# Final layernorm-and-residual stage: four slots instead of two, normalisation moved from VectorE to ScalarE, and a staggered VectorE loop

A Trainium2 kernel in raw Bass, reviewed for correctness before it was run.

## The reference

~~~python
import numpy as np
import jax
import jax.numpy as jnp
def _softmax(x, axis=-1):
    return jax.nn.softmax(x, axis=axis)
def _gelu(x):
    return jax.nn.gelu(x, approximate=True)
def _silu(x):
    return jax.nn.silu(x)
def _sigmoid(x):
    return jax.nn.sigmoid(x)
def _layernorm(x, axis=-1, eps=1e-05):
    m = jnp.mean(x, axis=axis, keepdims=True)
    v = jnp.var(x, axis=axis, keepdims=True)
    return (x - m) / jnp.sqrt(v + eps)
def _scatter_add(tgt, idx, src, axis=0):
    return tgt.at[idx].add(src)
def _segment_sum(src, seg, n):
    return jax.ops.segment_sum(src, seg, n)
kernel_name = 'mk_sandwich_d1_jaxref_r4_e3824c'
def setup_inputs(seed: int=0):
    np.random.seed(seed)
    _w = jnp.asarray
    def _L0_attn_setup():
        import jax, jax.numpy as jnp
        import numpy as np
        import math
        D_MODEL = 512
        NUM_HEAD = 16
        HEAD_DIM = D_MODEL // NUM_HEAD
        def _trunc_normal(key, shape, std):
            return jax.random.truncated_normal(key, -3.0, 3.0, shape, dtype=jnp.float32) * std
        key = jax.random.key(seed)
        kx, kp, ko = jax.random.split(key, 3)
        b, s = (4, 512)
        x = jax.random.normal(kx, (b, s, D_MODEL), dtype=jnp.float32)
        sigma_p = math.sqrt(2.0 / (D_MODEL + 3 * D_MODEL))
        w_project = _trunc_normal(kp, (3 * D_MODEL, D_MODEL), sigma_p)
        sigma_o = math.sqrt(2.0 / (D_MODEL + D_MODEL))
        w_out = _trunc_normal(ko, (D_MODEL, D_MODEL), sigma_o)
        return {'x': x, 'w_project': w_project, 'w_out': w_out}
    _L0_attn_in = _L0_attn_setup()
    def _L0_ffn_setup():
        import jax, jax.numpy as jnp
        import numpy as np
        E, K, H, F = (64, 6, 512, 192)
        G, KG = (8, 4)
        SHARED_F = 192
        SCALE = 2.5
        T = 2 * 256
        CAP = 2 * (T * K // E)
        def _grouped_topk(logits, bias):
            scores = jax.nn.sigmoid(logits.astype(jnp.float32))
            scores_b = scores + bias[None, :]
            gs = scores_b.reshape(-1, G, E // G)
            group_scores = jnp.sum(jax.lax.top_k(gs, 2)[0], axis=-1)
            gidx = jax.lax.top_k(group_scores, KG)[1]
            rows = jnp.arange(group_scores.shape[0])[:, None]
            group_mask = jnp.zeros_like(group_scores).at[rows, gidx].set(1.0)
            score_mask = jnp.repeat(group_mask, E // G, axis=-1) > 0
            tmp = jnp.where(score_mask, scores_b, -jnp.inf)
            topk_ids = jax.lax.top_k(tmp, K)[1]
            topk_w = jnp.take_along_axis(scores, topk_ids, axis=-1)
            topk_w = topk_w / jnp.sum(topk_w, axis=-1, keepdims=True)
            return (topk_w * SCALE, topk_ids)
        def _routed_moe(x, topk_w, topk_ids, w_gate, w_up, w_down):
            Tn = x.shape[0]
            flat_e = topk_ids.reshape(-1)
            order = jnp.argsort(flat_e)
            se = flat_e[order]
            pos = jnp.arange(Tn * K) - jnp.searchsorted(se, se, side='left')
            tok = order // K
            valid = pos < CAP
            slot = jnp.where(valid, pos, CAP)
            buf = jnp.zeros((E, CAP + 1, H), x.dtype).at[se, slot].set(x[tok])[:, :CAP]
            h = jax.nn.silu(jnp.einsum('ech,ehf->ecf', buf, w_gate)) * jnp.einsum('ech,ehf->ecf', buf, w_up)
            out = jnp.einsum('ecf,efh->ech', h, w_down)
            gathered = out[se, jnp.minimum(pos, CAP - 1)] * valid.astype(x.dtype)[:, None]
            w = topk_w.reshape(-1)[order].astype(x.dtype)[:, None]
            return jax.ops.segment_sum(gathered * w, tok, num_segments=Tn)
        key = jax.random.key(seed)
        ks = jax.random.split(key, 9)
        s = 0.02
        return dict(hidden_states=jax.random.normal(ks[0], (2, 256, H), jnp.float32), gate_w=jax.random.normal(ks[1], (H, E), jnp.float32) * s, bias=jax.random.normal(ks[2], (E,), jnp.float32) * s, w_gate=jax.random.normal(ks[3], (E, H, F), jnp.float32) * s, w_up=jax.random.normal(ks[4], (E, H, F), jnp.float32) * s, w_down=jax.random.normal(ks[5], (E, F, H), jnp.float32) * s, ws_gate=jax.random.normal(ks[6], (H, SHARED_F), jnp.float32) * s, ws_up=jax.random.normal(ks[7], (H, SHARED_F), jnp.float32) * s, ws_down=jax.random.normal(ks[8], (SHARED_F, H), jnp.float32) * s)
    _L0_ffn_in = _L0_ffn_setup()
    _d = {'L0_attn_x': _L0_attn_in['x'], 'L0_attn_w_project': _L0_attn_in['w_project'], 'L0_attn_w_out': _L0_attn_in['w_out'], 'L0_ffn_gate_w': _L0_ffn_in['gate_w'], 'L0_ffn_bias': _L0_ffn_in['bias'], 'L0_ffn_w_gate': _L0_ffn_in['w_gate'], 'L0_ffn_w_up': _L0_ffn_in['w_up'], 'L0_ffn_w_down': _L0_ffn_in['w_down'], 'L0_ffn_ws_gate': _L0_ffn_in['ws_gate'], 'L0_ffn_ws_up': _L0_ffn_in['ws_up'], 'L0_ffn_ws_down': _L0_ffn_in['ws_down']}
    _x0 = _d['L0_attn_x']
    _d['L0_attn_x'] = jax.random.normal(jax.random.fold_in(jax.random.key(seed), 1), (8, 1024, 512), dtype=_x0.dtype)
    del _x0
    return _d
def reference(L0_attn_x, L0_attn_w_project, L0_attn_w_out, L0_ffn_gate_w, L0_ffn_bias, L0_ffn_w_gate, L0_ffn_w_up, L0_ffn_w_down, L0_ffn_ws_gate, L0_ffn_ws_up, L0_ffn_ws_down):
    def _L0_attn_ref(x, w_project, w_out):
        import jax, jax.numpy as jnp
        import numpy as np
        import math
        D_MODEL = 512
        NUM_HEAD = 16
        HEAD_DIM = D_MODEL // NUM_HEAD
        def _trunc_normal(key, shape, std):
            return jax.random.truncated_normal(key, -3.0, 3.0, shape, dtype=jnp.float32) * std
        b, s, d = x.shape
        qkv = jnp.einsum('bsd,od->bso', x, w_project)
        qkv = qkv.reshape(b, s, 3, NUM_HEAD, HEAD_DIM)
        qkv = jnp.transpose(qkv, (2, 0, 3, 1, 4))
        q, k, v = (qkv[0], qkv[1], qkv[2])
        att = jnp.einsum('bhqd,bhkd->bhqk', q, k) / math.sqrt(HEAD_DIM)
        causal = jnp.triu(jnp.ones((s, s), dtype=bool), k=1)
        att = jnp.where(causal[None, None, :, :], jnp.float32(-1000000000.0), att)
        att = jax.nn.softmax(att, axis=-1)
        out = jnp.einsum('bhqk,bhkd->bhqd', att, v)
        out = jnp.transpose(out, (0, 2, 1, 3)).reshape(b, s, d)
        return jnp.einsum('bsd,od->bso', out, w_out)
    def _L0_ffn_ref(hidden_states, gate_w, bias, w_gate, w_up, w_down, ws_gate, ws_up, ws_down):
        import jax, jax.numpy as jnp
        import numpy as np
        E, K, H, F = (64, 6, 512, 192)
        G, KG = (8, 4)
        SHARED_F = 192
        SCALE = 2.5
        T = 2 * 256
        CAP = 2 * (T * K // E)
        def _grouped_topk(logits, bias):
            scores = jax.nn.sigmoid(logits.astype(jnp.float32))
            scores_b = scores + bias[None, :]
            gs = scores_b.reshape(-1, G, E // G)
            group_scores = jnp.sum(jax.lax.top_k(gs, 2)[0], axis=-1)
            gidx = jax.lax.top_k(group_scores, KG)[1]
            rows = jnp.arange(group_scores.shape[0])[:, None]
            group_mask = jnp.zeros_like(group_scores).at[rows, gidx].set(1.0)
            score_mask = jnp.repeat(group_mask, E // G, axis=-1) > 0
            tmp = jnp.where(score_mask, scores_b, -jnp.inf)
            topk_ids = jax.lax.top_k(tmp, K)[1]
            topk_w = jnp.take_along_axis(scores, topk_ids, axis=-1)
            topk_w = topk_w / jnp.sum(topk_w, axis=-1, keepdims=True)
            return (topk_w * SCALE, topk_ids)
        def _routed_moe(x, topk_w, topk_ids, w_gate, w_up, w_down):
            Tn = x.shape[0]
            flat_e = topk_ids.reshape(-1)
            order = jnp.argsort(flat_e)
            se = flat_e[order]
            pos = jnp.arange(Tn * K) - jnp.searchsorted(se, se, side='left')
            tok = order // K
            valid = pos < CAP
            slot = jnp.where(valid, pos, CAP)
            buf = jnp.zeros((E, CAP + 1, H), x.dtype).at[se, slot].set(x[tok])[:, :CAP]
            h = jax.nn.silu(jnp.einsum('ech,ehf->ecf', buf, w_gate)) * jnp.einsum('ech,ehf->ecf', buf, w_up)
            out = jnp.einsum('ecf,efh->ech', h, w_down)
            gathered = out[se, jnp.minimum(pos, CAP - 1)] * valid.astype(x.dtype)[:, None]
            w = topk_w.reshape(-1)[order].astype(x.dtype)[:, None]
            return jax.ops.segment_sum(gathered * w, tok, num_segments=Tn)
        orig_shape = hidden_states.shape
        x = hidden_states.reshape(-1, H)
        router_logits = x @ gate_w
        topk_w, topk_ids = _grouped_topk(router_logits, bias)
        y = _routed_moe(x, topk_w, topk_ids, w_gate, w_up, w_down)
        shared = jax.nn.silu(x @ ws_gate) * (x @ ws_up) @ ws_down
        return (y + shared).reshape(orig_shape)
    x = L0_attn_x
    x = x + _layernorm(_L0_attn_ref(_layernorm(x, axis=-1), L0_attn_w_project, L0_attn_w_out), axis=-1)
    x = x + _layernorm(_L0_ffn_ref(_layernorm(x, axis=-1), L0_ffn_gate_w, L0_ffn_bias, L0_ffn_w_gate, L0_ffn_w_up, L0_ffn_w_down, L0_ffn_ws_gate, L0_ffn_ws_up, L0_ffn_ws_down), axis=-1)
    return x
_drawn_inputs = setup_inputs
def setup_inputs(seed=0):
    import zlib
    import numpy as np
    out = dict(_drawn_inputs(seed))
    spreads = {}
    factors = {}
    for name, (base, spread) in spreads.items():
        noise = np.random.default_rng([zlib.crc32(name.encode()), seed]).standard_normal(out[name].shape)
        drawn = base * np.exp(spread * noise) if base else spread * noise
        out[name] = jnp.asarray(drawn.astype(out[name].dtype))
    for name, factor in factors.items():
        out[name] = (out[name] * factor).astype(out[name].dtype)
    return out
~~~

## The kernel before

This version passed the check below.

Parts that the change does not touch are left out, as marked.

~~~python
from contextlib import ExitStack
import concourse.bass as bass
from concourse import mybir
P = 128
F32 = mybir.dt.float32
F16 = mybir.dt.float16
BF16 = mybir.dt.bfloat16
U32 = mybir.dt.uint32
ALU = mybir.AluOpType
ACT = mybir.ActivationFunctionType
AX_X = mybir.AxisListType.X
S_X = 16.0
S_W = 64.0
S_QK = 4.0
S_V = 16.0
S_P = 1024.0
S_H = 64.0
M_HI = 4096.0
BIG = 1.0e30
NO_SLOT = 1.0e6
def sandwich_kernel(nc, x, w_qkv_t, w_out_t, gate_w, bias, w_gate, w_up, w_down, ws_gate, ws_up, ws_down, out):
    NB, SEQ, D = x.shape
    NT = SEQ // P
    C = D // P
    NH = 16
    DH = D // NH
    E = gate_w.shape[1]
    FF = w_gate.shape[2]
    FR = FF - P
    K = 6
    G, KG = 8, 4
    ROUTE_SCALE = 2.5
    CAP = 2 * (512 * K // E)
    TOK = NB * SEQ
    XW = D + E
    HPC = P // DH
    EPS = 1e-5
    FW = 2 * FF + E
    VC = 2 * DH + 2
    HALF = SEQ // 2
    HT = HALF // P
    SM_SCALE = float(DH) ** -0.5 / (S_QK * S_QK)
    LN_SP = 6.931471805599453
    GROUPS = []
# ... lines 45 to 47 left out
    NG = len(GROUPS)
# ... lines 49 to 58 left out
    xw_d = nc.dram_tensor("xw_rows", (TOK + P, XW), F32, kind="Internal").ap()
    x1_d = nc.dram_tensor("x_after_attention", (TOK, D), F32, kind="Internal").ap()
    y_d = nc.dram_tensor("ffn_rows", (TOK + P, D), F32, kind="Internal").ap()
    slot_d = nc.dram_tensor("token_of_slot", (CAP * E, 1), U32, kind="Internal").ap()
    outf = out.rearrange("b s d -> (b s) d")
    xf = x.rearrange("b s d -> (b s) d")
    with ExitStack() as ctx:
        def sb(name, cols, dt=F32, parts=P):
            return ctx.enter_context(nc.sbuf_tensor(name, [parts, cols], dt))
        def sem(name):
            return ctx.enter_context(nc.semaphore(name))
        def view(region, off, cols, dt=F32):
            words = cols * (4 if dt in (F32, U32) else 2) // 4
            ap = region[:, off:off + words]
# ... lines 73 to 108 left out
        orec = sb("orec", HT)[:, :].rearrange("p (i o) -> p i o", o=1)
        stats = sb("stats", NT * 6)[:, :].rearrange("p (t s) -> p t s", t=NT)
        mv = sb("mv", NT * 2)[:, :].rearrange("p (t s) -> p t s", t=NT)
        ve = sb("ve", NT)
# ... lines 113 to 116 left out
        rs2 = sb("rs2", 4)
        oT = view(pt, 0, 2 * 2 * D, F16).rearrange("p (n l s) -> p n l s", n=2, l=2)
        x2T = view(pt, 1024, 2 * 2 * D, F16).rearrange("p (n l s) -> p n l s", n=2, l=2)
        gex = view(pt, 2048, FF + E)
        grc = view(pt, 2304, FF)
        hid = view(pt, 2496, FF)
        hT = view(pt, 2688, 2 * 2 * P, F16).rearrange("p (l c s) -> p l c s", l=2, c=2)
        ysh = view(pt, 2944, 2 * D).rearrange("p (n d) -> p n d", n=2)
        def rt(k, n=NT * E):
            return view(stage, k * NT * E, n)
        sc = rt(0).rearrange("p (t e) -> p t e", t=NT)
        scb = rt(1).rearrange("p (t e) -> p t e", t=NT)
# ... lines 129 to 132 left out
        neg = rt(6).rearrange("p (t e) -> p t e", t=NT)
        sel_b = view(stage, 7 * NT * E, NT * E, BF16).rearrange("p (t e) -> p t e", t=NT)
        before_b = view(stage, 7 * NT * E + NT * E // 2, NT * E, BF16).rearrange("p (t e) -> p t e", t=NT)
        gpad = sb("gpad", NT * 2 * G)[:, :].rearrange("p (t g) -> p t g", t=NT)
        gout = sb("gout", NT * 2 * G)[:, :].rearrange("p (t g) -> p t g", t=NT)
# ... lines 138 to 145 left out
        PS = ctx.enter_context(nc.psum_tensor("PS", [P, 8 * 512], F32))
# ... lines 147 to 203 left out
        ff_exp = sem("ff_exp")
        h_step = sem("h_step")
        h_ready = sem("h_ready")
        th_psum = sem("th_psum")
        ht_hi = sem("ht_hi")
        ht_lo = sem("ht_lo")
        dn_psum = sem("dn_psum")
        y_sb = sem("y_sb")
        y_out = [sem("y_out0"), sem("y_out1")]
        r_step = sem("r_step")
        r_carry = sem("r_carry")
        sel_ready = sem("sel_ready")
        pos_psum = sem("pos_psum")
        wgt_ready = sem("wgt_ready")
        wgt_out = sem("wgt_out")
        slot_ready = sem("slot_ready")
        tok_ready = sem("tok_ready")
        slot_put = sem("slot_put")
        R = 4
        U = 8
        AHEAD = R - 1
        wup = view(stack, 0, R * 2 * C * FF).rearrange("p (n k c f) -> p n k c f", n=R, k=2, c=C)
        wdo = view(stack, R * 2 * C * FF, R * 2 * D).rearrange("p (n k d) -> p n k d", n=R, k=2)
        xg = view(xt_reg, 0, R * XW).rearrange("p (n d) -> p n d", n=R)
        xgT = view(xt_reg, R * XW, 2 * C * CAP).rearrange("p (n c s) -> p n c s", n=2, c=C)
        exg = view(xt_reg, R * XW + 2 * C * CAP, 2 * CAP).rearrange("p (k s) -> p k s", k=2)
        exh = view(xt_reg, R * XW + 2 * C * CAP + 2 * CAP, 2 * 2 * CAP).rearrange("p (n k s) -> p n k s", n=2, k=2)
        oe = view(xr_reg, 0, 2 * D).rearrange("p (n d) -> p n d", n=2)
        slots = view(xr_reg, 2 * D, E, U32)
        slot_c = view(xr_reg, 2 * D + E, U, U32)
        idx_in = sem("idx_in")
        w_in = [sem(f"w_in{n}") for n in range(R)]
        idx_c = sem("idx_c")
        xg_in = [sem(f"xg_in{n}") for n in range(R)]
        xgt_psum = sem("xgt_psum")
        xgt_sb = sem("xgt_sb")
        up_psum = sem("up_psum")
        e_exp = sem("e_exp")
        e_step = sem("e_step")
        e_hid = sem("e_hid")
        eo_psum = sem("eo_psum")
        oe_ready = sem("oe_ready")
        oe_free = sem("oe_free")
        added = sem("added")
        all_added = sem("all_added")
        FT = 4
        fy = view(stack, 0, 2 * FT * D).rearrange("p (n t d) -> p n t d", n=2, t=FT)
        fx = view(stack, 2 * FT * D, 2 * FT * D).rearrange("p (n t d) -> p n t d", n=2, t=FT)
        f_st = sb("f_st", 2 * FT * 6)[:, :].rearrange("p (n t s) -> p n t s", n=2, t=FT)
        f_mv = sb("f_mv", 2 * FT * 2)[:, :].rearrange("p (n t s) -> p n t s", n=2, t=FT)
        f_ve = sb("f_ve", 2 * FT)[:, :].rearrange("p (n t) -> p n t", n=2)
        f_rs = sb("f_rs", 2 * FT)[:, :].rearrange("p (n t) -> p n t", n=2)
        f_in = [sem("f_in0"), sem("f_in1")]
        f_stat = sem("f_stat")
        f_var = sem("f_var")
        f_eps = sem("f_eps")
        f_rstd = sem("f_rstd")
        f_norm = sem("f_norm")
        f_sum = sem("f_sum")
        f_out = [sem("f_out0"), sem("f_out1")]
        NF = TOK // (FT * P)
        def experts_sync(sp):
            sp.wait_ge(slot_put, NB * 16 * NT * K)
            sp.dma_start(slots[0:CAP, :], slot_d.rearrange("(s e) o -> s (e o)", e=E)).then_inc(idx_in, 16)
            with sp.Fori(0, E // R) as e0_turn:
                e0 = e0_turn * R
                for n in range(R):
                    sp.wait_ge(eo_psum, e0 + n + 1)
                    ups = lambda w: w[bass.ds(e0 + n, 1), :, :].rearrange("o (p c) f -> (o p) c f", c=C)
                    sp.dma_start(wup[:, n, 0, :, :], ups(w_gate)).then_inc(w_in[n], 16)
                    sp.dma_start(wup[:, n, 1, :, :], ups(w_up)).then_inc(w_in[n], 16)
                    down = w_down[bass.ds(e0 + n, 1), :, :].rearrange("o f d -> (o f) d")
                    sp.dma_start(wdo[:, n, 0, :], down[0:P, :]).then_inc(w_in[n], 16)
                    sp.dma_start(wdo[0:FR, n, 1, :], down[P:FF, :]).then_inc(w_in[n], 16)
            sp.wait_ge(all_added, 1)
            def final(i, n):
                rows = lambda d: d[bass.ds(i * (FT * P) + n * (FT * P), FT * P), :].rearrange("(t p) d -> p t d", p=P)
                sp.dma_start(fy[:, n, :, :], rows(y_d)).then_inc(f_in[n], 16)
                sp.dma_start(fx[:, n, :, :], rows(x1_d)).then_inc(f_in[n], 16)
            def store(i, n):
                sp.wait_ge(f_sum, i + n + 1)
                dst = outf[bass.ds(i * (FT * P) + n * (FT * P), FT * P), :].rearrange("(t p) d -> p t d", p=P)
                sp.dma_start(dst, fy[:, n, :, :]).then_inc(f_out[n], 16)
            final(0, 0)
            final(0, 1)
            with sp.Fori(0, (NF - 2) // 2) as i_turn:
                i = i_turn * 2
                for n in range(2):
                    store(i, n)
                    sp.wait_ge(f_out[n], i * 8 + 16)
                    final(i + 2, n)
            for n in range(2):
                store(NF - 2, n)
            for n in range(2):
                sp.wait_ge(f_out[n], 16 * NF // 2)
        def experts_pool(pool):
            g = nc.gpsimd
            def gather(e, n):
                g.tensor_copy(slot_c[0:CAP, n:n + 1], slots[0:CAP, bass.ds(e, 1)]).then_inc(idx_c, 1)
                hold("pool", pool, idx_c, e + 1)
                g.indirect_dma_start(out=xg[0:CAP, n % R, :], out_offset=None, in_=xw_d,
                                     in_offset=bass.IndirectOffsetOnAxis(ap=slot_c[0:CAP, n:n + 1], axis=0),
                                     bounds_check=TOK + P - 1, oob_is_err=True).then_inc(xg_in[n % R], 16)
            def add(e, n, first=False):
                hold("pool", pool, oe_ready, e + 1)
                if not first:
                    hold("pool", pool, added, e * 16)
                    pool.sem_inc(oe_free, 1)
                g.indirect_dma_start(out=y_d, out_offset=bass.IndirectOffsetOnAxis(ap=slot_c[0:CAP, n:n + 1], axis=0),
                                     in_=oe[0:CAP, n % 2, :], in_offset=None, bounds_check=TOK + P - 1,
                                     oob_is_err=True, compute_op=ALU.add).then_inc(added, 16)
            hold("pool", pool, idx_in, 16)
            for n in range(2):
                hold("pool", pool, xn_out[n], NB * NT * 8)
                hold("pool", pool, y_out[n], NB * NT * 8)
            hold("pool", pool, wgt_out, NB * 16)
            hold("pool", pool, eo_psum, R)
            for n in range(AHEAD):
                gather(n, n)
            for n in range(U):
                gather(n + AHEAD, (n + AHEAD) % U)
                add(n, n, n == 0)
            with pool.Fori(1, E // U - 1) as e0_turn:
                e0 = e0_turn * U
                for n in range(U):
                    gather(e0 + n + AHEAD, (n + AHEAD) % U)
                    add(e0 + n, n)
            for n in range(U):
                if n + AHEAD < U:
                    gather(E - U + n + AHEAD, n + AHEAD)
                add(E - U + n, n)
            hold("pool", pool, added, E * 16)
            pool.sem_inc(all_added, 1)
            with pool.Fori(0, NF // 2) as i_turn:
                i = i_turn * 2
                for n in range(2):
                    hold("pool", pool, f_var, i + n + 1)
                    g.tensor_scalar(f_ve[:, n, :], f_mv[:, n, :, 1], EPS, None, ALU.add).then_inc(f_eps, 1)
                    hold("pool", pool, f_eps, i + n + 1)
                    g.tensor_tensor(f_rs[:, n, :], f_ve[:, n, :], mhalf[:, 0:FT], ALU.pow).then_inc(f_rstd, 1)
        def experts_act(act):
            a = nc.scalar
            with act.Fori(0, E // 2) as e0_turn:
                e0 = e0_turn * 2
                for n in range(2):
                    act.wait_ge(xgt_psum, e0 + n + 1)
                    a.activation(xgT[:, n, :, :], bank(n, C * CAP).rearrange("p (c s) -> p c s", c=C),
                                 ACT.Copy).then_inc(xgt_sb, 1)
                    act.wait_ge(up_psum, e0 + n + 1)
                    act.wait_ge(e_hid, e0 + n + 1)
                    a.activation(exg[:, 0, :], bank(2 + n, CAP), ACT.Exp, scale=-1.0).then_inc(e_exp, 1)
                    a.activation(exg[0:FR, 1, :], bank(2 + n, CAP, CAP)[0:FR], ACT.Exp, scale=-1.0).then_inc(e_exp, 1)
        def experts_dve(dve):
            v = nc.vector
            dve.sem_inc(e_hid, 1)
            with dve.Fori(0, E // R) as e0_turn:
                e0 = e0_turn * R
                for n in range(R):
                    m = n % 2
                    dve.wait_ge(e_exp, (e0 + n) * 2 + 2)
                    blocks = [(0, P), (1, FR)]
                    k = (e0 + n) * 6
                    for i, (j, kp) in enumerate(blocks):
                        v.tensor_scalar(exg[0:kp, j, :], exg[0:kp, j, :], 1.0, None, ALU.add).then_inc(e_step, 1)
                    for i, (j, kp) in enumerate(blocks):
                        dve.wait_ge(e_step, k + i + 1)
                        v.reciprocal(exg[0:kp, j, :], exg[0:kp, j, :]).then_inc(e_step, 1)
                    for i, (j, kp) in enumerate(blocks):
                        dve.wait_ge(e_step, k + i + 3)
                        v.tensor_tensor(exh[0:kp, m, j, :], bank(2 + m, CAP, j * CAP)[0:kp], exg[0:kp, j, :],
                                        ALU.mult).then_inc(e_step, 1)
                    for i, (j, kp) in enumerate(blocks):
                        dve.wait_ge(e_step, k + i + 5)
                        ins = v.tensor_tensor(exh[0:kp, m, j, :], bank(2 + m, CAP, (2 + j) * CAP)[0:kp],
                                              exh[0:kp, m, j, :], ALU.mult)
                    ins.then_inc(e_hid, 1)
                    weigh(dve, e0 + n, n)
            with dve.Fori(0, NF // 2) as i_turn:
                i = i_turn * 2
                for n in range(2):
                    dve.wait_ge(f_in[n], i * 16 + 32)
                    for t in range(FT):
                        ins = v.bn_stats(f_st[:, n, t, :], fy[:, n, t, :])
                    ins.then_inc(f_stat, 1)
                    hold("dve", dve, f_stat, i + n + 1)
                    for t in range(FT):
                        ins = v.bn_aggr(f_mv[:, n, t, :], f_st[:, n, t, :])
                    ins.then_inc(f_var, 1)
                for n in range(2):
                    dve.wait_ge(f_rstd, i + n + 1)
                    for t in range(FT):
                        ins = v.tensor_scalar(fy[:, n, t, :], fy[:, n, t, :], f_mv[:, n, t, 0:1], f_rs[:, n, t:t + 1],
                                              ALU.subtract, ALU.mult)
                    ins.then_inc(f_norm, 1)
                    dve.wait_ge(f_norm, i + n + 1)
                    v.tensor_tensor(fy[:, n, :, :], fy[:, n, :, :], fx[:, n, :, :], ALU.add).then_inc(f_sum, 1)
        def weigh(dve, e, n):
            dve.wait_ge(eo_psum, R + e + 1)
            dve.wait_ge(oe_free, e + 1)
            nc.vector.tensor_scalar(oe[0:CAP, n % 2, :], bank(4 + n % 2)[0:CAP], xg[0:CAP, n, bass.ds(D + e, 1)], None,
                                    ALU.mult).then_inc(oe_ready, 1)
        def experts_pe(pe):
            mm = nc.tensor.matmul
            pe.drain().then_inc(eo_psum, R)
            def turn(e, n, round_):
                pe.wait_ge(xg_in[n], round_)
                for c in range(C):
                    ins = nc.tensor.transpose(bank(n % 2, CAP, c * CAP), xg[0:CAP, n, c:D:C], ident[0:CAP, 0:CAP])
                ins.then_inc(xgt_psum, 1)
            def up(e, n, round_):
                pe.wait_ge(xgt_sb, e + 1)
                pe.wait_ge(w_in[n], round_)
                for k in range(2):
                    for j, kp in ((0, P), (1, FR)):
                        for c in range(C):
                            ins = mm(bank(2 + n % 2, CAP, (2 * k + j) * CAP)[0:kp], wup[:, n, k, c, j * P:j * P + kp],
                                     xgT[:, n % 2, c, :], start=c == 0, stop=c == C - 1)
                ins.then_inc(up_psum, 1)
            def down(e, n):
                pe.wait_ge(e_hid, e + 2)
                mm(bank(4 + n % 2)[0:CAP], exh[:, n % 2, 0, :], wdo[:, n, 0, :], start=True, stop=False)
                mm(bank(4 + n % 2)[0:CAP], exh[0:FR, n % 2, 1, :], wdo[0:FR, n, 1, :], start=False,
                   stop=True).then_inc(eo_psum, 1)
            def steady(j, i, q):
                turn(j + 2, (i + 2) % R, q * 4 + (16 if i + 2 < R else 32))
                up(j + 1, (i + 1) % R, q * 16 + (64 if i + 1 < R else 128))
                down(j, i)
            turn(0, 0, 16)
            turn(1, 1, 16)
            up(0, 0, 64)
            with pe.Fori(0, (E - R) // R) as e0_turn:
                e0 = e0_turn * R
                for i in range(R):
                    steady(e0 + i, i, e0)
            for i in range(R - 2):
                steady(E - R + i, i, E - R)
            up(E - 1, R - 1, (E // R) * 64)
            down(E - 2, R - 2)
            down(E - 1, R - 1)
        slot_init = sb("slot_init", E, U32)
        cols_i = sb("cols_i", E, U32)
        N_CONST = 16
        block = ctx.enter_context(nc.Block())
        w32 = view(stack, 0, C * 3 * D).rearrange("p (c o) -> p c o", c=C)
        wo32 = view(stack, C * 3 * D, C * D).rearrange("p (c o) -> p c o", c=C)
        wff32 = view(stack, C * 4 * D, C * FW).rearrange("p (c o) -> p c o", c=C)
        wdn32 = view(stack, C * 4 * D + C * FW, 2 * D).rearrange("p (c o) -> p c o", c=2)
        SPLITS = [(w32, wqkv, P), (wo32, wo, P), (wff32, wff, P),
                  (wdn32[:, 0, :], wdn[:, :, 0, :], P), (wdn32[0:FR, 1, :], wdn[0:FR, :, 1, :], FR)]
        X1S = NT + 3 * NT
        HS = 4 * NT
        RS = 66
# ... lines 456 to 459 left out
        def _(sp):
# ... lines 461 to 467 left out
            ld(wdn32[0:FR, 1, :], ws_down[P:FF, :])
            ld(bias_b[:, :], bias.partition_broadcast(P))
            sp.wait_ge(s_const, N_CONST)
            sp.dma_start(xw_d[TOK:TOK + P, :], zeros_row[:, :]).then_inc(s_init, 16)
            sp.dma_start(y_d[TOK:TOK + P, :], zeros_row[:, 0:D]).then_inc(x1_out, 16)
            sp.dma_start(slot_d.rearrange("(s e) o -> s (e o)", e=E), slot_init[0:CAP, :]).then_inc(s_init, 16)
            with sp.Fori(0, NB) as b:
                sp.wait_ge(x1_out, b * (16 * NT) + 16)
                for n in range(2):
                    src = xf[bass.ds(b * SEQ + n * HALF, HALF), :].rearrange("(t p) d -> p t d", p=P)
                    sp.dma_start(xr[:, n * HT:(n + 1) * HT, :], src).then_inc(x_in[n], 16)
                for pc in range(4):
                    sp.wait_ge(qkv_lo, b * 24 + 4 * pc + 4)
                    dst, parts = (stq, (0, 0, 1)) if pc < 2 else (stk, (0, 1, 0))
                    for g in range(HPC):
                        for r, part in enumerate(parts):
# ... lines 484 to 507 left out
        def _(pool):
# ... lines 509 to 515 left out
            inc(g.memset(ones_b[:, :], 1.0))
            inc(g.memset(mhalf[:, :], -0.5))
            inc(g.memset(zeros_row[:, :], 0.0))
            pool.wait_ge(s_const, 8)
# ... lines 520 to 529 left out
            def put_slots(b):
                hold("pool", pool, slot_ready, b + 1)
                for t in range(NT):
                    for k in range(K):
                        g.indirect_dma_start(
                            out=slot_d, out_offset=bass.IndirectOffsetOnAxis(ap=slot_i[:, t, k:k + 1], axis=0),
                            in_=tok_i[:, t:t + 1], in_offset=None, bounds_check=CAP * E - 1,
                            oob_is_err=False).then_inc(slot_put, 16)
            def first_norm(b):
                hold("pool", pool, ln_stat, b + 1)
                g.tensor_scalar(ve[:, :], mv[:, :, 1], EPS, None, ALU.add).then_inc(ln_eps, 1)
                hold("pool", pool, ln_eps, b + 1)
                g.tensor_tensor(rstd[:, :], ve[:, :], mhalf[:, :], ALU.pow).then_inc(ln_rstd, 1)
            def later_norms(b):
                for t in range(NT):
                    for k in range(2):
# ... lines 546 to 548 left out
                        hold("pool", pool, statv, b * (2 * NT) + n + 1)
                        g.tensor_scalar(ve2[:, c:c + 1], mv2[:, c, 1:2], eps, None, ALU.add).then_inc(pow_in, 1)
                        hold("pool", pool, pow_in, b * (2 * NT) + n + 1)
                        g.tensor_tensor(rs2[:, c:c + 1], ve2[:, c:c + 1], mhalf[:, 0:1], ALU.pow).then_inc(pow_out, 1)
            def count_before(b):
                hold("pool", pool, sel_ready, b + 1)
                for t in range(NT):
                    g.tensor_copy(before_b[:, t, :], carry[:, :]).then_inc(r_carry, 1)
                    hold("pool", pool, r_carry, b * (2 * NT) + 2 * t + 1)
                    g.tensor_tensor(carry[:, :], carry[:, :], sel[:, t, :], ALU.add).then_inc(r_carry, 1)
                    hold("pool", pool, r_carry, b * (2 * NT) + 2 * t + 2)
            pool.wait_ge(s_const, N_CONST)
# ... lines 561 to 565 left out
            with pool.Fori(0, NB - 1) as b:
# ... lines 567 to 570 left out
                hold("pool", pool, slot_put, b * (16 * NT * K) + 16 * NT * K)
                g.tensor_scalar(tok_f[:, :], tok_i[:, :], float(SEQ), None, ALU.add).then_inc(tok_ready, 1)
                hold("pool", pool, tok_ready, 2 * b + 2)
                g.tensor_copy(tok_i[:, :], tok_f[:, :]).then_inc(tok_ready, 1)
# ... lines 575 to 580 left out
        def _(act):
            a = nc.scalar
            act.wait_ge(s_wld, 16 * 8)
            for src, dst, parts in SPLITS:
                a.activation(dst[:, 0], src, ACT.Copy, scale=S_W).then_inc(s_whi, 1)
            def exps(b, h, peeled):
                for gi in range(NG):
# ... lines 588 to 592 left out
                    a.activation(p32[:, gi % 2, 0:w], bank(2 * (gi % 2), w), ACT.Exp, bias=ln_sp[:, 0:1],
                                 scale=SM_SCALE).then_inc(exp_done, 1)
                    if not ph_by_dve[gi]:
                        if not (peeled and gi < 3):
# ... lines 597 to 605 left out
            with act.Fori(0, NB) as b:
                for t in range(NT):
                    act.wait_ge(xt_psum, b * NT + t + 1)
                    a.activation(xT[:, 0, :, t * P:(t + 1) * P], bank(6 + t % 2).rearrange("p (c s) -> p c s", c=C),
                                 ACT.Copy, scale=S_X).then_inc(xt_hi, 1)
                for n in range(24):
                    act.wait_ge(qkv_psum, b * 24 + n + 1)
                    if n < 16:
                        if n % 4 == 0 and n >= 8:
                            act.wait_ge(stacked[(n // 4) % 2], b * (2 * 16 * 12) + 16 * 12)
                        a.activation(stg[:, (n // 4) % 2, 0, (n // 2) % 2, (n % 2) * 512:(n % 2) * 512 + 512], bank(n % 4),
                                     ACT.Copy, scale=S_QK / (S_X * S_W)).then_inc(qkv_hi, 1)
                    else:
                        a.activation(vv[:, n - 16, :, 0:DH], bank(n % 4).rearrange("p (h d) -> p h d", h=NH),
                                     ACT.Copy, scale=S_V / (S_X * S_W)).then_inc(qkv_hi, 1)
                act.wait_ge(mt_psum, b + 1)
                a.activation(mrow[:, 0, :], bank(6, P), ACT.Copy, scale=-1.0 / M_HI).then_inc(m_hi, 1)
                exps(b, 0, True)
                with act.Fori(1, NH) as h:
# ... lines 625 to 627 left out
                for s in range(NT + 3):
# ... lines 629 to 633 left out
                    if 2 <= s < NT + 2:
                        act.wait_ge(ff_psum, b * NT + s - 2 + 1)
                        if s > 2:
                            act.wait_ge(h_ready, b * NT + s - 2)
                        a.activation(gex[:, :], bank(2 + s % 2, FF + E), ACT.Exp, scale=-1.0 / (S_X * S_W)).then_inc(ff_exp, 1)
                    if s >= 3:
                        t = s - 3
                        act.wait_ge(dn_psum, b * NT + t + 1)
                        if t >= 2:
                            act.wait_ge(y_out[t % 2], (b * (NT // 2) + t // 2) * 16)
                        a.activation(ysh[:, t % 2, :], bank(4), ACT.Copy, scale=1.0 / (S_H * S_W)).then_inc(y_sb, 1)
                    if 2 <= s < NT + 2:
                        act.wait_ge(th_psum, b * NT + s - 2 + 1)
                        if s >= 3:
                            act.wait_ge(dn_psum, b * NT + s - 2)
                        sc_h = S_H / (S_X * S_W) ** 2
                        a.activation(hT[:, 0, 0, :], bank(5, P), ACT.Copy, scale=sc_h).then_inc(ht_hi, 1)
                        a.activation(hT[0:FR, 0, 1, :], bank(5, P, P)[0:FR], ACT.Copy, scale=sc_h).then_inc(ht_hi, 1)
                    if 1 <= s < NT + 1:
                        act.wait_ge(tx_psum, b * NT + s - 1 + 1)
                        if s >= 3:
                            act.wait_ge(ff_psum, b * NT + s - 2)
                        a.activation(x2T[:, (s - 1) % 2, 0, :], bank(7), ACT.Copy, scale=S_X).then_inc(x2_hi, 1)
                for n in range(2):
                    act.wait_ge(y_out[n], (b * (NT // 2) + NT // 2) * 16)
            experts_act(act)
        def routing(dve, b):
# ... lines 661 to 709 left out
            step(v.tensor_copy(sel_b, sel))
            v.tensor_tensor(wgt, sc, sel, ALU.mult).then_inc(sel_ready, 1)
            dve.wait_ge(sel_ready, b + 1)
            link(v.reduce_sum(wsum[:, :, :], wgt, AX_X))
            link(v.reciprocal(wsum[:, :, :], wsum[:, :, :]))
            v.scalar_tensor_tensor(out=wgt, in0=wgt, scalar=ROUTE_SCALE, in1=wsum[:, :, :].to_broadcast((P, NT, E)),
                                   op0=ALU.mult, op1=ALU.mult).then_inc(wgt_ready, 1)
            dve.wait_ge(pos_psum, b + 1)
            pos = bank(6, NT * E).rearrange("p (t e) -> p t e", t=NT)
# ... lines 719 to 727 left out
            dve.wait_ge(tok_ready, 2 * b + 1)
            v.tensor_scalar(slot_i[:, :, :], top8[:, :, :], -1.0, None, ALU.mult).then_inc(slot_ready, 1)
            assert k[0] == RS, k[0]
        @block.vector
        def _(dve):
# ... lines 733 to 740 left out
            for n, (src, dst, parts) in enumerate(SPLITS):
                dve.wait_ge(s_whi, n + 1)
                v.scalar_tensor_tensor(out=dst[:, 1], in0=src, scalar=S_W, in1=dst[:, 0], op0=ALU.mult,
                                       op1=ALU.subtract).then_inc(s_wlo, 1)
            dve.wait_ge(s_wlo, len(SPLITS))
            vi(v.memset(stq[3 * DH:P, :, :], 0.0))
# ... lines 747 to 752 left out
            def probs(b, h, peeled):
                for gi in range(NG):
# ... lines 755 to 765 left out
                    v.tensor_tensor(phl[:, gi % 3, 1, 0:w], p32[:, gi % 2, 0:w], phl[:, gi % 3, 0, 0:w],
                                    ALU.subtract).then_inc(pl_done, 1)
                    if gi == 2 and not peeled:
                        attn_out(2 * (b * NH + h) - 1, h - 1, 1)
                    if gi == 4:
                        attn_out(2 * (b * NH + h), h, 0)
            def attn_out(n, h, half):
                dve.wait_ge(olo_done, n + 1)
                ob = o_bank(half)
                v.tensor_tensor(osum[:, :, :], ob[:, :, 0:DH], olo[:, half, :, :], ALU.add).then_inc(o_step, 1)
                v.reciprocal(orec[:, :, :], ob[:, :, DH:DH + 1]).then_inc(o_step, 1)
                dve.wait_ge(o_step, 2 * n + 2)
                v.tensor_tensor(o_sb[:, half * HT:(half + 1) * HT, bass.ds(h * DH, DH)], osum[:, :, :],
                                orec[:, :, :].to_broadcast((P, HT, DH)), ALU.mult).then_inc(o_done, 1)
            with dve.Fori(0, NB) as b:
                for t in range(NT):
                    if t % HT == 0:
                        dve.wait_ge(x_in[t // HT], b * 16 + 16)
                    v.bn_stats(stats[:, t, :], xr[:, t, :]).then_inc(x1_step, 1)
                hold("dve", dve, x1_step, b * X1S + NT)
                for t in range(NT):
# ... lines 787 to 789 left out
                for s in range(NT + 1):
                    if s < NT:
                        if s >= 2:
                            dve.wait_ge(xt_psum, b * NT + s - 1)
                        v.tensor_scalar(xn[:, s % 2, :], xr[:, s, :], mv[:, s, 0:1], rstd[:, s:s + 1],
                                        ALU.subtract, ALU.mult).then_inc(xn_ready, 1)
                    if s >= 1:
                        t = s - 1
                        dve.wait_ge(xt_hi, b * NT + t + 1)
                        v.scalar_tensor_tensor(out=xT[:, 1, :, t * P:(t + 1) * P],
                                               in0=bank(6 + t % 2).rearrange("p (c s) -> p c s", c=C), scalar=S_X,
                                               in1=xT[:, 0, :, t * P:(t + 1) * P], op0=ALU.mult,
                                               op1=ALU.subtract).then_inc(xt_lo, 1)
                for n in range(24):
                    dve.wait_ge(qkv_hi, b * 24 + n + 1)
                    if n < 16:
                        sl = lambda l: stg[:, (n // 4) % 2, l, (n // 2) % 2, (n % 2) * 512:(n % 2) * 512 + 512]
                        v.scalar_tensor_tensor(out=sl(1), in0=bank(n % 4), scalar=S_QK / (S_X * S_W), in1=sl(0),
                                               op0=ALU.mult, op1=ALU.subtract).then_inc(qkv_lo, 1)
                    else:
                        v.scalar_tensor_tensor(out=vv[:, n - 16, :, DH + 1:2 * DH + 1],
                                               in0=bank(n % 4).rearrange("p (h d) -> p h d", h=NH),
                                               scalar=S_V / (S_X * S_W), in1=vv[:, n - 16, :, 0:DH],
                                               op0=ALU.mult, op1=ALU.subtract).then_inc(qkv_lo, 1)
                with dve.Fori(0, NH) as h:
                    for i in range(NT):
# ... lines 816 to 819 left out
                v.scalar_tensor_tensor(out=mrow[:, 1, :], in0=mrow[:, 0, :], scalar=M_HI, in1=bank(6, P),
                                       op0=ALU.mult, op1=ALU.add).then_inc(m_lo, 1)
                probs(b, 0, True)
                with dve.Fori(1, NH) as h:
# ... lines 824 to 834 left out
                for s in range(NT + 3):
                    if s < NT:
                        dve.wait_ge(ot_hi, b * NT + s + 1)
                        v.tensor_tensor(oT[:, s % 2, 1, :], bank(6), oT[:, s % 2, 0, :], ALU.subtract).then_inc(ot_lo, 1)
                    if 2 <= s < NT + 2:
                        t = s - 2
# ... lines 841 to 848 left out
                        hlink(v.tensor_tensor(hid[:, :], fb[:, 0:FF], grc[:, :], ALU.mult))
                        v.tensor_tensor(hid[:, :], fb[:, FF + E:FW], hid[:, :], ALU.mult).then_inc(h_ready, 1)
                    if s < NT:
                        dve.wait_ge(a_psum, b * NT + s + 1)
                        c = (2 * s) % 4
                        link(v.bn_stats(st2[:, c, :], bank(s % 2)))
                        v.bn_aggr(mv2[:, c, :], st2[:, c, :]).then_inc(statv, 1)
                    if 2 <= s < NT + 2:
                        t = s - 2
                        sc_h = S_H / (S_X * S_W) ** 2
                        dve.wait_ge(ht_hi, 2 * (b * NT + t) + 2)
                        v.scalar_tensor_tensor(out=hT[:, 1, 0, :], in0=bank(5, P), scalar=sc_h, in1=hT[:, 0, 0, :],
                                               op0=ALU.mult, op1=ALU.subtract).then_inc(ht_lo, 1)
                        v.scalar_tensor_tensor(out=hT[0:FR, 1, 1, :], in0=bank(5, P, P)[0:FR], scalar=sc_h,
                                               in1=hT[0:FR, 0, 1, :], op0=ALU.mult, op1=ALU.subtract).then_inc(ht_lo, 1)
                    if s < NT:
                        dve.wait_ge(pow_out, b * (2 * NT) + 2 * s + 1)
# ... lines 866 to 869 left out
                        link(v.tensor_scalar(xn[:, s % 2, :], bank(s % 2), mv2[:, c, 0:1], rs2[:, c:c + 1],
                                             ALU.subtract, ALU.mult))
                        v.tensor_tensor(xr[:, s, :], xr[:, s, :], xn[:, s % 2, :], ALU.add).then_inc(x1_ready, 1)
                        dve.wait_ge(x1_ready, b * NT + s + 1)
                        link(v.bn_stats(st2[:, c + 1, :], xr[:, s, :]))
                        v.bn_aggr(mv2[:, c + 1, :], st2[:, c + 1, :]).then_inc(statv, 1)
                    if 1 <= s < NT + 1:
                        t = s - 1
                        dve.wait_ge(x2_hi, b * NT + t + 1)
                        v.scalar_tensor_tensor(out=x2T[:, t % 2, 1, :], in0=bank(7), scalar=S_X, in1=x2T[:, t % 2, 0, :],
                                               op0=ALU.mult, op1=ALU.subtract).then_inc(x2_lo, 1)
                    if s < NT:
                        dve.wait_ge(pow_out, b * (2 * NT) + 2 * s + 2)
                        v.tensor_scalar(xn[:, s % 2, :], xr[:, s, :], mv2[:, c + 1, 0:1], rs2[:, c + 1:c + 2],
                                        ALU.subtract, ALU.mult).then_inc(xn2_ready, 1)
                for n in range(2):
                    dve.wait_ge(xn_out[n], (b * (NT // 2) + NT // 2) * 16)
# ... lines 887 to 1041 left out
def kernel(**inputs):
# ... lines 1043 to 1056 left out
    for name, a in laid.items():
        a = _np.ascontiguousarray(a)
        arrays[f"in_{name}_dram"] = a
        args.append(nc.dram_tensor(f"in_{name}_dram", a.shape, _mybir.dt.from_np(a.dtype), kind="ExternalInput").ap())
    shape = laid["x"].shape
    args.append(nc.dram_tensor("out_0_dram", shape, _mybir.dt.float32, kind="ExternalOutput").ap())
# ... lines 1063 to 1066 left out
~~~

## The change

The last stage reads the FFN rows and the saved attention residual, normalises each row and stores the sum. The change deepens its pipeline from two to four slots of four row tiles, so that loads and stores overlap more compute. VectorE keeps the statistics and the residual add, with statistics running two groups ahead of the add. GpSimd also produces `-mean * rstd`, and ScalarE applies the norm as `Identity(scale * y + bias)` with per-partition scale and bias.

~~~diff
--- before.py
+++ after.py
@@ -245,23 +245,26 @@
         oe_ready = sem("oe_ready")
         oe_free = sem("oe_free")
         added = sem("added")
         all_added = sem("all_added")
-        FT = 4
-        fy = view(stack, 0, 2 * FT * D).rearrange("p (n t d) -> p n t d", n=2, t=FT)
-        fx = view(stack, 2 * FT * D, 2 * FT * D).rearrange("p (n t d) -> p n t d", n=2, t=FT)
-        f_st = sb("f_st", 2 * FT * 6)[:, :].rearrange("p (n t s) -> p n t s", n=2, t=FT)
-        f_mv = sb("f_mv", 2 * FT * 2)[:, :].rearrange("p (n t s) -> p n t s", n=2, t=FT)
-        f_ve = sb("f_ve", 2 * FT)[:, :].rearrange("p (n t) -> p n t", n=2)
-        f_rs = sb("f_rs", 2 * FT)[:, :].rearrange("p (n t) -> p n t", n=2)
-        f_in = [sem("f_in0"), sem("f_in1")]
+        FT, FS = 4, 4
+        fy = view(stack, 0, FS * FT * D).rearrange("p (n t d) -> p n t d", n=FS, t=FT)
+        fx = view(stack, FS * FT * D, FS * FT * D).rearrange("p (n t d) -> p n t d", n=FS, t=FT)
+        f_st = sb("f_st", FS * FT * 6)[:, :].rearrange("p (n t s) -> p n t s", n=FS, t=FT)
+        f_mv = sb("f_mv", FS * FT * 2)[:, :].rearrange("p (n t s) -> p n t s", n=FS, t=FT)
+        f_ve = sb("f_ve", FS * FT)[:, :].rearrange("p (n t) -> p n t", n=FS)
+        f_rs = sb("f_rs", FS * FT)[:, :].rearrange("p (n t) -> p n t", n=FS)
+        f_nm = sb("f_nm", FS * FT)[:, :].rearrange("p (n t) -> p n t", n=FS)
+        f_pow = sem("f_pow")
+        f_mr = sem("f_mr")
+        f_in = [sem(f"f_in{n}") for n in range(FS)]
         f_stat = sem("f_stat")
         f_var = sem("f_var")
         f_eps = sem("f_eps")
         f_rstd = sem("f_rstd")
         f_norm = sem("f_norm")
         f_sum = sem("f_sum")
-        f_out = [sem("f_out0"), sem("f_out1")]
+        f_out = [sem(f"f_out{n}") for n in range(FS)]
         NF = TOK // (FT * P)
         def experts_sync(sp):
             sp.wait_ge(slot_put, NB * 16 * NT * K)
             sp.dma_start(slots[0:CAP, :], slot_d.rearrange("(s e) o -> s (e o)", e=E)).then_inc(idx_in, 16)
@@ -283,20 +286,20 @@
             def store(i, n):
                 sp.wait_ge(f_sum, i + n + 1)
                 dst = outf[bass.ds(i * (FT * P) + n * (FT * P), FT * P), :].rearrange("(t p) d -> p t d", p=P)
                 sp.dma_start(dst, fy[:, n, :, :]).then_inc(f_out[n], 16)
-            final(0, 0)
-            final(0, 1)
-            with sp.Fori(0, (NF - 2) // 2) as i_turn:
-                i = i_turn * 2
-                for n in range(2):
+            for n in range(FS):
+                final(0, n)
+            with sp.Fori(0, NF // FS - 1) as i_turn:
+                i = i_turn * FS
+                for n in range(FS):
                     store(i, n)
-                    sp.wait_ge(f_out[n], i * 8 + 16)
-                    final(i + 2, n)
-            for n in range(2):
-                store(NF - 2, n)
-            for n in range(2):
-                sp.wait_ge(f_out[n], 16 * NF // 2)
+                    sp.wait_ge(f_out[n], i * (16 // FS) + 16)
+                    final(i + FS, n)
+            for n in range(FS):
+                store(NF - FS, n)
+            for n in range(FS):
+                sp.wait_ge(f_out[n], 16 * NF // FS)
         def experts_pool(pool):
             g = nc.gpsimd
             def gather(e, n):
                 g.tensor_copy(slot_c[0:CAP, n:n + 1], slots[0:CAP, bass.ds(e, 1)]).then_inc(idx_c, 1)
@@ -333,15 +336,19 @@
                     gather(E - U + n + AHEAD, n + AHEAD)
                 add(E - U + n, n)
             hold("pool", pool, added, E * 16)
             pool.sem_inc(all_added, 1)
-            with pool.Fori(0, NF // 2) as i_turn:
-                i = i_turn * 2
-                for n in range(2):
+            with pool.Fori(0, NF // FS) as i_turn:
+                i = i_turn * FS
+                for n in range(FS):
                     hold("pool", pool, f_var, i + n + 1)
                     g.tensor_scalar(f_ve[:, n, :], f_mv[:, n, :, 1], EPS, None, ALU.add).then_inc(f_eps, 1)
                     hold("pool", pool, f_eps, i + n + 1)
-                    g.tensor_tensor(f_rs[:, n, :], f_ve[:, n, :], mhalf[:, 0:FT], ALU.pow).then_inc(f_rstd, 1)
+                    g.tensor_tensor(f_rs[:, n, :], f_ve[:, n, :], mhalf[:, 0:FT], ALU.pow).then_inc(f_pow, 1)
+                    hold("pool", pool, f_pow, i + n + 1)
+                    g.tensor_tensor(f_ve[:, n, :], f_mv[:, n, :, 0], f_rs[:, n, :], ALU.mult).then_inc(f_mr, 1)
+                    hold("pool", pool, f_mr, i + n + 1)
+                    g.tensor_scalar(f_nm[:, n, :], f_ve[:, n, :], -1.0, None, ALU.mult).then_inc(f_rstd, 1)
         def experts_act(act):
             a = nc.scalar
             with act.Fori(0, E // 2) as e0_turn:
                 e0 = e0_turn * 2
@@ -352,8 +359,16 @@
                     act.wait_ge(up_psum, e0 + n + 1)
                     act.wait_ge(e_hid, e0 + n + 1)
                     a.activation(exg[:, 0, :], bank(2 + n, CAP), ACT.Exp, scale=-1.0).then_inc(e_exp, 1)
                     a.activation(exg[0:FR, 1, :], bank(2 + n, CAP, CAP)[0:FR], ACT.Exp, scale=-1.0).then_inc(e_exp, 1)
+            with act.Fori(0, NF // FS) as i_turn:
+                i = i_turn * FS
+                for n in range(FS):
+                    act.wait_ge(f_rstd, i + n + 1)
+                    for t in range(FT):
+                        ins = a.activation(fy[:, n, t, :], fy[:, n, t, :], ACT.Identity, bias=f_nm[:, n, t:t + 1],
+                                           scale=f_rs[:, n, t:t + 1])
+                    ins.then_inc(f_norm, 1)
         def experts_dve(dve):
             v = nc.vector
             dve.sem_inc(e_hid, 1)
             with dve.Fori(0, E // R) as e0_turn:
@@ -377,27 +392,34 @@
                         ins = v.tensor_tensor(exh[0:kp, m, j, :], bank(2 + m, CAP, (2 + j) * CAP)[0:kp],
                                               exh[0:kp, m, j, :], ALU.mult)
                     ins.then_inc(e_hid, 1)
                     weigh(dve, e0 + n, n)
-            with dve.Fori(0, NF // 2) as i_turn:
-                i = i_turn * 2
-                for n in range(2):
-                    dve.wait_ge(f_in[n], i * 16 + 32)
-                    for t in range(FT):
-                        ins = v.bn_stats(f_st[:, n, t, :], fy[:, n, t, :])
-                    ins.then_inc(f_stat, 1)
-                    hold("dve", dve, f_stat, i + n + 1)
-                    for t in range(FT):
-                        ins = v.bn_aggr(f_mv[:, n, t, :], f_st[:, n, t, :])
-                    ins.then_inc(f_var, 1)
-                for n in range(2):
-                    dve.wait_ge(f_rstd, i + n + 1)
-                    for t in range(FT):
-                        ins = v.tensor_scalar(fy[:, n, t, :], fy[:, n, t, :], f_mv[:, n, t, 0:1], f_rs[:, n, t:t + 1],
-                                              ALU.subtract, ALU.mult)
-                    ins.then_inc(f_norm, 1)
-                    dve.wait_ge(f_norm, i + n + 1)
-                    v.tensor_tensor(fy[:, n, :, :], fy[:, n, :, :], fx[:, n, :, :], ALU.add).then_inc(f_sum, 1)
+            def stats(i, n):
+                dve.wait_ge(f_in[n], i * (32 // FS) + 32)
+                for t in range(FT):
+                    ins = v.bn_stats(f_st[:, n, t, :], fy[:, n, t, :])
+                ins.then_inc(f_stat, 1)
+                hold("dve", dve, f_stat, i + n + 1)
+                for t in range(FT):
+                    ins = v.bn_aggr(f_mv[:, n, t, :], f_st[:, n, t, :])
+                ins.then_inc(f_var, 1)
+            def residual(i, n):
+                dve.wait_ge(f_norm, i + n + 1)
+                v.tensor_tensor(fy[:, n, :, :], fy[:, n, :, :], fx[:, n, :, :], ALU.add).then_inc(f_sum, 1)
+            stats(0, 0)
+            stats(0, 1)
+            with dve.Fori(0, NF // FS - 1) as i_turn:
+                i = i_turn * FS
+                for n in range(FS):
+                    residual(i, n)
+                    if n < FS - 2:
+                        stats(i, n + 2)
+                    else:
+                        stats(i + FS, n + 2 - FS)
+            for n in range(FS):
+                residual(NF - FS, n)
+                if n < FS - 2:
+                    stats(NF - FS, n + 2)
         def weigh(dve, e, n):
             dve.wait_ge(eo_psum, R + e + 1)
             dve.wait_ge(oe_free, e + 1)
             nc.vector.tensor_scalar(oe[0:CAP, n % 2, :], bank(4 + n % 2)[0:CAP], xg[0:CAP, n, bass.ds(D + e, 1)], None,
~~~

## The check

The check is the build for the chip, then a run in the instruction-level simulator with its race detector on. The run must end, and the outputs must be finite and agree with the reference within bounds. The ways it can end:

A. it passes
B. a data race: two accesses to the same memory (SBUF, PSUM or DRAM) that nothing orders, a PSUM bank conflict among them
C. a semaphore race: a wait that different increments can meet, or an increment or clear that is not ordered with a wait and can change what the wait sees
D. deadlock or hang: instructions wait on each other for ever, whether the build finds the cycle, the simulator stops, or the run times out
E. NaN or inf turns up in an output or on the way
F. wrong values: finite, but they differ from the reference by more than the check allows
G. a read of memory that was never written or still holds another tile's data, or an access out of bounds
H. the build refuses the kernel: no space, an operand or instruction that the hardware rules do not allow, or a check of the builder such as low-precision accumulation
I. the chip stops the program with an error

## The review, before the run

**Space.** `fy` and `fx` now take 2 × 4·4·512 = 16384 words of `stack`. The size of `stack` is not shown. `stq` and `stk` appear to be 16 heads × 1024 fp16 each, 8192 words apiece, and the memset of `stq` after `s_wlo` shows that this memory aliases the weight staging. That gives exactly 16384 words. The small tiles grow by 96 words, 384 bytes per partition, and six semaphores are added. SBUF looks well filled, so this is a residual build risk.

**Reuse of `stack`.** `wup` and `wdo` cover words 0 to 10239. The first `final` follows `sp.wait_ge(all_added, 1)`. That chains through `added`, `oe_ready` and `eo_psum` to the last down matmul, so every weight read and earlier attention read is finished.

**Trip counts.** NF = 8192/512 = 16.
- SP preloads groups 0–3. Three trips store 0–11 and load 4–15, and the tail stores 12–15.
- VectorE runs stats 0 and 1, three trips (residual 0–11, stats 2–13), then a tail with residual 12–15 and stats 14 and 15. Each is done 16 times, in ascending order.
- GpSimd and ScalarE make 4 × 4 = 16 passes.

**Semaphores.**
- `f_in[n]` gains 32 per use. The wait `i * (32 // FS) + 32` is 32k+32 for i = 4k, and `stats(i + FS, n + 2 - FS)` gives 32(k+1)+32 on the right slot.
- `f_out[n]` waits for 16k+16 and ends at 64, which is four stores.
- `f_stat`, `f_var`, `f_eps`, `f_pow`, `f_mr`, `f_rstd`, `f_norm` and `f_sum` each have one producer engine and step by one per group, so `i + n + 1` is exact.
- Two loads share `f_in[n]`, but the wait needs both in full. The next pair is issued only after `f_out[n]`, which follows that wait.

**Data order on `fy`/`fx`.** The chain is load, `f_in`, `bn_stats`, `f_stat`, `bn_aggr`, `f_var`, GpSimd, `f_rstd`, ScalarE in place, `f_norm`, residual, `f_sum`, store, `f_out`, reload. Every handover has a wait. ScalarE increments only on its fourth activation, which suffices because that engine is strict FIFO.

**Small tiles, four groups apart.** `stats(j+4)` follows `residual(j+2)`, which waits for `f_norm >= j+3`. ScalarE has then finished group j, and so has GpSimd. Hence `f_mv[n]` and `f_st[n]` may be rewritten. GpSimd's later writes to `f_ve`, `f_rs` and `f_nm` wait on the resulting `f_var`. Within one group, `f_ve` is overwritten only after `hold(... f_pow ...)` and read again only after `hold(... f_mr ...)`. ScalarE sees `f_rs` as well as `f_nm`, because GpSimd held on `f_pow` before the `f_rstd` instruction.

**Deadlock.** The tightest place is `stats(i+4, 0)` straight after `residual(i, 2)`. It needs the reload of slot 0, which needs only `f_sum >= i+1`, already given by `residual(i, 0)`. Slot 1 needs `f_sum >= i+2`, also given. SP's in-order store, wait and reload never needs a later VectorE step.

**Operands and numerics.** The Trainium skill's page "ScalarE: Activation LUTs" states that scale and bias may be per-partition pointer operands, and that identity is a cheap filler function. `f_rs[:, n, t:t + 1]` and `f_nm[:, n, t:t + 1]` are fp32 [128, 1]. `y*rstd + (-mean*rstd)` equals the old expression up to fp32 rounding. `f_mv[:, n, :, 0]` is the mean column, as the old `f_mv[:, n, t, 0:1]` was.

**Names.** The local `def stats` shadows the outer tile only inside `experts_dve`, which never uses that tile. The attention loop's `stats[:, t, :]` sits in another function.

**Least trusted.** The exact fit of `fy` plus `fx` in `stack`, with the slightly larger SBUF total, because those allocations are not visible.

Chances: A 88%, B 3%, C 1%, D 1%, E 0.5%, F 1.5%, G 1%, H 3.5%, I 0.5%.

Forecast: A.

## The result

The version passed the check.

## Which parts matter

Each of these was run through the same check:

- the change without its part at lines 287 to 298 (from `final(0, 0)`) of the kernel before: deadlocked ("DeadlockException: Deadlock detected! / simulate(): machine quiescent with 13 timeline(s) still parked — deadlock: /   core 0 I-1613: parked on SemWait { wait: SyncWait { sync_type: semaphore, id: 202, ant_name: Some("f_var"), wait_mode: sem_ge_reg, wait_value: None, wait_reg: Some("Pool_tmp_1610") }, receive_overhead_ns: 8 }")
- the change without its part at lines 356 to 399 (from `def experts_dve(dve):`) of the kernel before: read memory that it had not written, or went out of bounds ("RuntimeError: Attempt to read data for sbuf tensor f_mv (id: 52) accessed memory that's uninitialized")

## Why

**The slot count has to agree on four engines.** The run with the old SP part (lines 287 to 298) shows this. `f_in` then has four semaphores, but the old part calls `final` only for slots 0 and 1, so nothing raises `f_in[2]`.

In code order, VectorE does `stats(0, 0)`, `stats(0, 1)` and `residual(0, 0)`, then stops in `stats(0, 2)`, which waits for `f_in[2]` to reach 32. `residual(0, 1)` stands after that point, so SP's second store waits for `f_sum` of 2. GpSimd has served two groups and waits for `f_var` of 3. The tool's parked instruction is that last kind: a wait on `f_var` with a Pool register. The stops on VectorE and SP are counted from the code, since the message prints only one waiter.

The run without the part at lines 356 to 399 shows the other side. That part covers the new ScalarE loop and the new VectorE loop. The old VectorE loop writes `f_mv[:, 0]` and `f_mv[:, 1]` only. Its third group, on trip 1 with n = 0, goes into slot 0 and raises `f_var` to 3. GpSimd's new loop then reads `f_mv[:, 2, :, 1]`, which was never written, as the message says of `f_mv`. The semaphore value was right and the slot was wrong.

**Wait values per slot.** Each slot now serves every fourth group. At i = 4, `i * (32 // FS) + 32` is 64, which is two loads of two DMAs. With the old factor, `i * 16 + 32` would be 96 there. VectorE would wait in `stats(4, 0)` for group 8. SP issues `final(8, 0)` only after `store(4, 0)`, which needs `residual(4, 0)`, later in VectorE's order. That is a deadlock (not run). `i * (16 // FS) + 16` gives 32 at i = 4. The old `i * 8 + 16` would ask for 48, a third store that SP has not yet issued (not run).

**Statistics run two groups ahead.** `stats(i + FS, n + 2 - FS)` needs a reload of slot 0 or 1. Before it, VectorE has already done `residual(i, 0)` or `residual(i, 1)`, so SP can store and reload that slot. Had statistics run five groups ahead in this loop, with `stats` of group j+5 after the residual of group j, each from group 4 on would stand before the residual that frees its slot, and VectorE and SP would wait on each other (not run).

**The GpSimd chain.** `f_ve` holds two values in a group: the input of the pow, then the output of `f_mv[:, n, :, 0]` times `f_rs`. `hold("pool", pool, f_pow, i + n + 1)` separates the two and makes `f_rs` complete before it is read. `f_rstd` now sits on the last instruction, which writes `f_nm`. Left on the pow, it would let ScalarE read `f_nm` too early (not run).

**In-place normalisation.** ScalarE rewrites `fy[:, n, t, :]` only after `f_rstd`, which follows `f_var` and so the `bn_stats` reads. VectorE adds `fx` after `f_norm`. SP stores after `f_sum` and reloads after `f_out[n]`.

**Numerics.** `rstd * y + (-mean * rstd)` is the old expression regrouped. The outputs stayed within the bounds.

**Not settled.** The two runs take out large parts. No run removes a single hold, moves one semaphore or changes the distance of two. The size of `stack` is in lines left out; only the passing build shows that 16384 words fit. Nothing shown says whether the version is faster.

## On a chip

The pass covers values, ordering and build, but not speed or the rounding of `ACT.Identity` on silicon. The Trainium skill's page "ScalarE: Activation LUTs" lists identity with a 1-ULP table budget and as a filler in every table set, so little risk is expected there. No chip run is shown.

## The review in hindsight

The forecast was right. The deciding step was the trip count together with the deadlock paragraph: the reload that `stats(i+4, 0)` waits for "needs only `f_sum >= i+1`, already given by `residual(i, 0)`". Counting each slot on SP, VectorE, GpSimd and ScalarE is also what the two partial runs bear out, since one fails with SP left on the old two-slot scheme and the other with the old VectorE loop and no ScalarE loop.

One step was weaker than it sounds. "That gives exactly 16384 words" rests on a guess about `stq` and `stk`. The printed code proves only the weight staging, which ends at 8192 + 1792 + 1024 = 11008 words. The review did mark this as its least trusted place. The line "every weight read and earlier attention read is finished" would also have been firmer with `pe.drain().then_inc(eo_psum, R)` quoted, since the new tiles reach past the words the experts use.

## What to carry to other kernels

When a ring grows from two slots to more, check every engine that walks it: slot index, preload count, loop step and the factor in each per-slot wait. Code left on the old count gave a deadlock here in one run and, in the other, a read of a slot never written although the shared count was met. When work moves to another engine, check that the semaphore it waits on sits on the last instruction that produces its operands.
